# A change to a kernel

A Trainium2 kernel in raw Bass. Each change is traced through the code before it is run; then its result is given, and at the end why.

## The inputs

From the reference program:

~~~python
kernel_name = 'mk_flamingo_gated_d2_seqx_r8_daa9d4'
~~~

The reference program's inputs, by name, type and shape:

~~~text
x: float32 [16, 64, 256]
ctx_2048: float32 [16, 64, 256]
g_xattn: float32 [2]
g_ffn: float32 [2]
L0_xattn_ln_w: float32 [256]
L0_xattn_ln_b: float32 [256]
L0_xattn_wq: float32 [2048, 256]
L0_xattn_wq_scale: float32 []
L0_xattn_q_in_scale: float32 [256]
L0_xattn_wqx: float32 [2048, 256]
L0_xattn_wqx_scale: float32 []
L0_xattn_qx_in_scale: float32 [256]
L0_xattn_wk: float32 [1024, 256]
L0_xattn_wk_scale: float32 []
L0_xattn_k_in_scale: float32 [256]
L0_xattn_wv: float32 [1024, 256]
L0_xattn_wv_scale: float32 []
L0_xattn_v_in_scale: float32 [256]
L0_xattn_w_kv_x: float32 [2048, 256]
L0_xattn_qln_w: float32 [128]
L0_xattn_qln_b: float32 [128]
L0_xattn_kln_w: float32 [128]
L0_xattn_kln_b: float32 [128]
L0_xattn_qxln_w: float32 [128]
L0_xattn_qxln_b: float32 [128]
L0_xattn_kxln_w: float32 [128]
L0_xattn_kxln_b: float32 [128]
L0_xattn_wproj: float32 [256, 4096]
L0_xattn_proj_w_scale: float32 []
L0_xattn_proj_in_scale: float32 []
L0_xattn_proj_smooth: float32 [4096]
L0_ffn_router_w: float32 [32, 256]
L0_ffn_w_gate: float32 [32, 256, 96]
L0_ffn_w_up: float32 [32, 256, 96]
L0_ffn_w_down: float32 [32, 96, 256]
L1_xattn_gamma: float32 []
L1_ffn_gate_W_packed: int32 [2048, 128]
L1_ffn_gate_scales: float32 [2048, 8]
L1_ffn_up_W_packed: int32 [2048, 128]
L1_ffn_up_scales: float32 [2048, 8]
L1_ffn_down_W_packed: int32 [256, 1024]
L1_ffn_down_scales: float32 [256, 64]
~~~

## The kernel

This version passes the check below. Parts that the changes do not touch are left out, as marked.

~~~python
from contextlib import ExitStack
import numpy as np
import concourse.bass as bass
from concourse import mybir
ALU = mybir.AluOpType
ACT = mybir.ActivationFunctionType
AX = mybir.AxisListType
F32 = mybir.dt.float32
F32R = mybir.dt.float32r
BF16 = mybir.dt.bfloat16
U16 = mybir.dt.uint16
FP8 = mybir.dt.float8e4
I32 = mybir.dt.int32
P = 128
BATCH, SEQ, HID = 16, 64, 256
TOKENS = BATCH * SEQ
TILES = TOKENS // P
CH = HID // P
HEADS, GROUPS, HD = 16, 8, 128
HPG = HEADS // GROUPS
EPS = 1e-5
FP8_MAX = 448.0
V_LNW, V_LNB, V_IN, V_HLN, V_SMOOTH, V_SCALAR = 0, 2, 4, 12, 20, 52
S_WQ, S_WQX, S_WK, S_WV, S_PW, S_PI, S_GX0, S_GX1, S_GF0, S_GF1, S_GAMMA = range(V_SCALAR, V_SCALAR + 11)
N_VEC = V_SCALAR + 11
EXPERTS, EXPERT_ROWS = 32, 96
# ... lines 27 to 30 left out
def keep_busy(nc, k, bank, count):
    for _ in range(count):
        nc.tensor.matmul(k.ps[:, bank, :].rearrange("p (r n) -> p r n", r=4), k.ident[:],
                         k.ident[:].unsqueeze(1).broadcast_to([P, 4, P]), start=True, stop=True)
# ... lines 35 to 43 left out
def row_rstd(nc, pool, mv, rstd, half_neg, stats_in, s0, chain, c0, halves=(0, 1), twice=False):
    for f in halves:
        cols = slice(4 * f, 4 * f + 4)
        pool.wait_ge(stats_in, s0 + 8 * f + 8)
        nc.gpsimd.tensor_scalar(rstd[:, cols], mv[:, cols, 1], *((1.0 + EPS, EPS * EPS) if twice else (1.0, EPS)), ALU.mult, ALU.add
                                ).then_inc(chain, 1)
        pool.wait_ge(chain, c0 + 2 * f + 1)
        nc.gpsimd.tensor_tensor(rstd[:, cols], rstd[:, cols], half_neg[:, cols], ALU.pow).then_inc(chain, 1)
def row_scale(nc, dve, x, h, mv, rstd, rstd_in, d0, done, halves=(0, 1)):
    for n in range(4 * halves[0], 4 * halves[-1] + 4):
        if n % 4 == 0:
            dve.wait_ge(rstd_in, d0 + 2 * (n // 4) + 2)
        nc.vector.tensor_scalar(h[:, n, :], x[:, n, :], mv[:, n, 0:1], rstd[:, n:n + 1],
                                ALU.subtract, ALU.mult).then_inc(done, 1)
def round_to_fp8(nc, chain, y, e, out):
    chain(nc.vector.tensor_scalar(y, y, -FP8_MAX, FP8_MAX, ALU.max, ALU.min))
    chain(nc.vector.tensor_scalar(e.bitcast(U16), y.bitcast(U16), 0x7F80, None, ALU.bitwise_and))
    chain(nc.vector.tensor_scalar(e, e, 2.0 ** -6, 24.0, ALU.max, ALU.mult))
    chain(nc.vector.tensor_tensor(y, y, e, ALU.add))
    chain(nc.vector.tensor_tensor(out, y, e, ALU.subtract))
def gated_attention(nc, k, a):
    x, ident, vec, ps = k.x, k.ident, k.vec, k.ps
    with ExitStack() as st:
        sb = lambda name, shape, dt: st.enter_context(nc.sbuf_tensor(name, shape, dt))
        sem = lambda name: st.enter_context(nc.semaphore(name))
        ctx_in = sb("ctx_in", [P, CH, TOKENS], F32)
        h_rows = sb("h_rows", [P, TILES, HID], F32)
        stats = sb("stats", [P, TILES, 6], F32)
        mv = sb("mv", [P, TILES, 2], F32)
        row_std = sb("row_std", [P, TILES], F32)
# ... lines 74 to 77 left out
        xq = sb("xq", [P, 4, CH, TOKENS], F32R)
# ... lines 79 to 83 left out
        CENTRED = 6
        w_in = sb("w_in", [P, CH, NB * P], F32)
        w_mean = sb("w_mean", [P, CH, CENTRED], F32)
        wp_in = sb("wp_in", [P, 2 * HPG, HID], F32)
        wt_hi = sb("wt_hi", [P, 2, CH, NB * P], F32R)
        wt_lo = sb("wt_lo", [P, 2, CH, NB * P], F32R)
        wp_hi = sb("wp_hi", [P, 2 * HPG, HID], F32R)
        wp_lo = sb("wp_lo", [P, 2 * HPG, HID], F32R)
        qT = sb("qT", [P, 2, BATCH, HPG, SEQ], F32)
        kT = sb("kT", [P, 2, TOKENS], F32)
        v_rows = sb("v_rows", [P, 3, 4, 2 * HD], F32)
        qn = sb("qn", [P, 2, 6, HD], F32)
        square = sb("square", [P, 2, 6, HD], BF16)
        sumsq = sb("sumsq", [P, 2, 6], F32)
        rstd = sb("rstd6", [P, 2, 6], F32)
        mx = sb("mx", [P, 2, 8], F32)
        total = sb("total", [P, 2, 8], F32)
        probs = sb("probs", [P, 2, 8, SEQ], F32)
        pT = sb("pT", [P, 4, P], F32)
        y16 = scaled16[:].rearrange("p r c k n -> p r (c k n)")[:, :, 0:HPG * 512].rearrange("p r (h n) -> p r h n", h=HPG)
# ... lines 104 to 124 stand in the diff
                if g > 0:
                    sp.wait_ge(s["wt_lo_done"], CH * g)
                sp.dma_start(w_in[:], a["wt"][g]).then_inc(s["w_in"], 16)
            def load_output_weights(g):
                if g > 0:
                    sp.wait_ge(s["wp_lo_done"], g)
                sp.dma_start(wp_in[:], a["wp"][g]).then_inc(s["wp_in"], 16)
# ... lines 132 to 138 left out
            for g in range(1, GROUPS):
# ... lines 140 to 142 left out
        def _(pe):
            mm = nc.tensor.matmul
            def project(h, i):
                n, par = 4 * h + i, h // 2 % 2
                first, tokens = PROJ + 2 * (i % 2), slice((4 * (h % 2) + i) * P, (4 * (h % 2) + i) * P + P)
# ... lines 148 to 155 left out
                for bank, col, width, kind, wcol in ((0, 0, 256, 0, 0), (0, 256, 256, 1, 256), (1, 0, 128, 2, 512),
# ... lines 157 to 159 left out
                    else:
                        terms = [(xq[:, kind], wt_hi[:, par]), (xq[:, kind], wt_lo[:, par])]
                    steps = [(c, l, w) for c in range(CH) for l, w in terms]
                    for j, (c, left, w) in enumerate(steps):
                        last = mm(ps[:, first + bank, col:col + width], left[:, c, tokens], w[:, c, wcol:wcol + width],
                                  start=(j == 0), stop=(j == len(steps) - 1))
                last.then_inc(s["proj_ready"], 1)
            def turn_tile(h, i):
                n, bank = 4 * h + i, PROJ + 2 * (i % 2)
# ... lines 169 to 175 left out
            def scores(u, r):
                if 2 * u + r == 0:
                    pe.wait_ge(s["affine_done"], 4 * CH)
                if r == 0:
                    pe.wait_ge(s["tq_copied"], 2 * u + 2)
                    pe.wait_ge(s["tk_copied"], 4 * u + 4)
                if 2 * u + r > 0:
                    pe.wait_ge(s["shifted"], 2 * u + r)
                for b in range(8):
                    batch = 8 * (u % 2) + b
                    for head in range(HPG):
                        last = mm(ps[SEQ * head:SEQ * head + SEQ, S_BANK, b * SEQ:b * SEQ + SEQ], qT[:, r, batch, head, :],
                                  kT[:, r, batch * SEQ:batch * SEQ + SEQ], start=True, stop=True)
                last.then_inc(s["scores_ready"], 1)
            def turn_probs(u, r):
                pe.wait_ge(s["probs_ready"], 2 * u + r + 1)
                if 2 * u + r > 0:
                    pe.wait_ge(s["pt_copied"], 2 * u + r)
                for pair in range(4):
                    last = nc.tensor.transpose(ps[:, PT_BANK, pair * P:pair * P + P],
                                               probs[:, r, 2 * pair:2 * pair + 2, :].rearrange("p b t -> p (b t)"), ident[:])
                last.then_inc(s["pt_ready"], 1)
            def values(u, r):
# ... lines 199 to 213 stand in the diff
            def outputs(u):
                pe.wait_ge(s["catq_ready"], 2 * u + 2)
                pe.wait_ge(s["wp_lo_done"], u // 2 + 1)
                for j in range(2):
                    for q in range(2):
# ... lines 219 to 228 stand in the diff
                    project(h, 0)
                    project(h, 1)
                if is_unit(h - 2):
                    turn_probs(h - 2, 1)
                if is_unit(h - 1):
                    scores(h - 1, 0)
                if here:
                    turn_tile(h, 0)
                if is_unit(h - 2):
                    values(h - 2, 1)
                if is_unit(h - 1):
                    scores(h - 1, 1)
# ... lines 241 to 244 left out
                if is_unit(h - 1):
                    turn_probs(h - 1, 0)
                if is_unit(h - 2):
                    outputs(h - 2)
# ... lines 249 to 251 left out
                if is_unit(h - 1):
                    values(h - 1, 0)
            pe.wait_ge(s["ident_in"], 16)
            for q in range(4):
                pe.wait_ge(s["row_normed"], 2 * q + 2)
                for c in range(CH):
                    for t in range(2):
                        last = nc.tensor.transpose(ps[:, ROW_BANKS[q], c * 256 + t * P:c * 256 + t * P + P],
# ... lines 260 to 268 stand in the diff
                act.wait_ge(s["wt_centred"], CH * g + c + 1)
                for cols, kind in W_BLOCKS:
                    scale = 1.0 if kind is None else w_scale[:, CH * kind + c:CH * kind + c + 1]
                    last = nc.scalar.activation(wt_hi[:, g % 2, c, cols], w_in[:, c, cols], ACT.Copy, scale=scale)
                last.then_inc(s["wt_hi_done"], 1)
            def output_weights_high(g):
                act.wait_ge(s["wp_in"], 16 * g + 16)
                if g > 0:
                    act.wait_ge(s["out_ready"], 4 * g)
                nc.scalar.copy(wp_hi[:].rearrange("p f o -> p (f o)"), wp_in[:].rearrange("p f o -> p (f o)")
                               ).then_inc(s["wp_hi_done"], 1)
            def squares(h, i):
# ... lines 281 to 285 left out
                for j in range(6):
                    bank = PROJ + 2 * (i % 2) + j // 4
                    last = nc.scalar.activation(square[:, i % 2, j, :], ps[:, bank, (j % 4) * P:(j % 4) * P + P], ACT.Square,
                                                scale=float(HD) ** -0.5, accum_out=sumsq[:, i % 2, j:j + 1])
                last.then_inc(s["sq_done"], 1)
            def copy_values(h, i):
                if h >= 3:
                    act.wait_ge(s["pv_ready"], 4 * (h - 3) + 4)
                nc.scalar.copy(v_rows[:, h % 3, i, :], ps[:, PROJ + 2 * (i % 2) + 1, 256:512]).then_inc(s["v_copied"], 1)
            def keys(h, i):
                t = 4 * (h % 2) + i
                act.wait_ge(s["tk_ready"], 4 * h + i + 1)
                if i % 2:
                    for r in range(2):
                        nc.scalar.activation(qT[:, r, 2 * t:2 * t + 2].rearrange("p b h s -> p h b s"),
                                             ps[:, PROJ + 2, 256 * r:256 * r + 256].rearrange("p (h b s) -> p h b s", h=HPG, b=2),
                                             ACT.Identity, bias=vec[:, V_HLN + 2 * r + 1:V_HLN + 2 * r + 2],
                                             scale=vec[:, V_HLN + 2 * r:V_HLN + 2 * r + 1])
                for r in range(2):
                    last = nc.scalar.activation(kT[:, r, t * P:t * P + P], ps[:, PROJ + 2 * (i % 2) + 1, r * P:r * P + P],
                                                ACT.Identity, bias=vec[:, V_HLN + 5 + 2 * r:V_HLN + 6 + 2 * r],
                                                scale=vec[:, V_HLN + 4 + 2 * r:V_HLN + 5 + 2 * r])
                last.then_inc(s["tk_copied"], 1)
            def take(u, r):
                if u > 0:
                    act.wait_ge(s["catq_ready"], 2 * (u - 1) + r + 1)
# ... lines 312 to 318 stand in the diff
                    last.then_inc(s[f"cat_taken{r}"], 1)
            def exponent(u, r):
                act.wait_ge(s["shifted"], 2 * u + r + 1)
                nc.scalar.activation(probs[:, r], probs[:, r], ACT.Exp, scale=float(HD) ** -0.5).then_inc(s["exp_done"], 1)
            def probs_out(u, r):
                act.wait_ge(s["pt_ready"], 2 * u + r + 1)
                if 2 * u + r > 0:
                    act.wait_ge(s["pv_ready"], 4 * u + 2 * r)
                nc.scalar.copy(pT[:].rearrange("p q m -> p (q m)"), ps[:, PT_BANK, :]).then_inc(s["pt_copied"], 1)
            def step(h):
                g, here = h // 2, is_unit(h)
# ... lines 330 to 334 left out
                if is_unit(h - 2):
                    probs_out(h - 2, 1)
                if here:
                    keys(h, 0)
                if is_unit(h - 1):
                    exponent(h - 1, 0)
                if is_unit(h - 2):
                    take(h - 2, 1)
                if here:
                    keys(h, 1)
                if h % 2 == 1 and g + 1 < GROUPS:
                    weights_high(g + 1, 1)
                if h % 2 == 0 and h > 0 and g + 1 < GROUPS:
# ... lines 348 to 355 left out
                if is_unit(h - 1):
                    probs_out(h - 1, 0)
                    exponent(h - 1, 1)
# ... lines 359 to 363 left out
                if h % 2 == 1 and g < GROUPS:
                    output_weights_high(g)
                if is_unit(h - 1):
                    take(h - 1, 0)
            act.dma_start(vec[:], a["vec"]).then_inc(s["v_in"], 16)
            act.wait_ge(s["v_in"], 16)
            nc.scalar.activation(k.gain[:, :], vec[:, S_GX0:S_GF1 + 1], ACT.Tanh)
# ... lines 371 to 374 left out
            def scale_rows(q):
# ... lines 376 to 378 left out
                for c in range(CH):
                    nc.scalar.activation(lnT[:, c * 256:c * 256 + 256], ps[:, ROW_BANKS[q], c * 256:c * 256 + 256], ACT.Identity,
                                         bias=vec[:, V_LNB + c:V_LNB + c + 1], scale=vec[:, V_LNW + c:V_LNW + c + 1]
                                         ).then_inc(s["affine_done"], 1)
                if q >= 2:
                    act.wait_ge(s["quantised"], q - 1)
                for c in range(CH):
                    act.wait_ge(s["affine_done"], CH * q + c + 1)
# ... lines 387 to 399 stand in the diff
            nc.gpsimd.memset(k.half_neg[:], -0.5).then_inc(s["row_std_done"], 1)
            pool.wait_ge(s["row_std_done"], 1)
            row_rstd(nc, pool, mv, row_std, k.half_neg, s["stats_done"], 0, s["row_std_done"], 1, twice=True)
            nc.gpsimd.memset(acc[:], 0.0).then_inc(s["acc_zeroed"], 1)
            def rstd_of(h, i):
                n = 4 * h + i
# ... lines 406 to 408 left out
                nc.gpsimd.tensor_tensor(rstd[:, i % 2, :], sumsq[:, i % 2, :], k.eps[:, 0:6], ALU.add
# ... lines 410 to 413 left out
            def normalise_probs(u, r):
                pool.wait_ge(s["rtotal_done"], 2 * u + r + 1)
                nc.gpsimd.tensor_tensor(probs[:, r], probs[:, r], total[:, r, :].unsqueeze(2).broadcast_to([P, 8, SEQ]),
                                        ALU.mult).then_inc(s["probs_ready"], 1)
            def step(h):
                g, here = h // 2, is_unit(h)
                if here:
                    rstd_of(h, 0)
                    rstd_of(h, 1)
                if is_unit(h - 1):
                    normalise_probs(h - 1, 0)
                if here:
                    rstd_of(h, 2)
# ... lines 427 to 434 stand in the diff
                n = [0]
                def chain(ins):
                    n[0] += 1
                    if n[0] == 5:
                        ins.then_inc(s["quantised"], 1)
                    else:
# ... lines 441 to 445 left out
                round_to_fp8(nc, chain, scaled16[:, j % 2], power16[:], xq[:, :, :, j * 256:j * 256 + 256].rearrange("p k c n -> p c k n"))
            def sum_weights(g, c):
                if c == 0:
                    dve.wait_ge(s["w_in"], 16 * g + 16)
                nc.vector.tensor_reduce(w_mean[:, c, :], w_in[:, c, 0:CENTRED * P].rearrange("p (b d) -> p b d", b=CENTRED),
                                        AX.X, ALU.add).then_inc(s["wt_summed"], 1)
            def centre_weights(g, c):
                dve.wait_ge(s["wt_summed"], CH * g + c + 1)
                rows = w_in[:, c, 0:CENTRED * P].rearrange("p (b d) -> p b d", b=CENTRED)
                nc.vector.scalar_tensor_tensor(rows, w_mean[:, c, :].unsqueeze(2).broadcast_to([P, CENTRED, HD]), -1.0 / HD, rows,
                                               ALU.mult, ALU.add).then_inc(s["wt_centred"], 1)
            def weights_low(g, c):
                dve.wait_ge(s["wt_hi_done"], CH * g + c + 1)
                for cols, kind in W_BLOCKS:
                    low, high = wt_lo[:, g % 2, c, cols], wt_hi[:, g % 2, c, cols].bitcast(F32)
                    if kind is None:
                        last = nc.vector.tensor_tensor(low, w_in[:, c, cols], high, ALU.subtract)
                    else:
                        last = nc.vector.scalar_tensor_tensor(low, w_in[:, c, cols], w_scale[:, CH * kind + c:CH * kind + c + 1], high,
                                                              ALU.mult, ALU.subtract)
                last.then_inc(s["wt_lo_done"], 1)
            def output_weights_low(g):
                dve.wait_ge(s["wp_hi_done"], g + 1)
                nc.vector.tensor_tensor(wp_lo[:].rearrange("p f o -> p (f o)"), wp_in[:].rearrange("p f o -> p (f o)"),
                                        wp_hi[:].rearrange("p f o -> p (f o)").bitcast(F32), ALU.subtract).then_inc(s["wp_lo_done"], 1)
            def normalise(h, i):
                n, bank = 4 * h + i, PROJ + 2 * (i % 2)
# ... lines 473 to 475 left out
                nc.vector.tensor_tensor(qn[:, i % 2, 0:4, :], ps[:, bank, :].rearrange("p (h d) -> p h d", h=4),
                                        rstd[:, i % 2, 0:4].unsqueeze(2).broadcast_to([P, 4, HD]), ALU.mult)
                dve.wait_ge(s["v_copied"], n + 1)
                nc.vector.tensor_tensor(qn[:, i % 2, 4:6, :], ps[:, bank + 1, 0:256].rearrange("p (h d) -> p h d", h=2),
                                        rstd[:, i % 2, 4:6].unsqueeze(2).broadcast_to([P, 2, HD]), ALU.mult
                                        ).then_inc(s["normed"], 1)
            def queries(h, i):
                t = 4 * (h % 2) + i
                dve.wait_ge(s["tq_ready"], 4 * h + i + 1)
                for r in range(2):
                    last = nc.vector.tensor_scalar(qT[:, r, 2 * t:2 * t + 2].rearrange("p b h s -> p h b s"),
                                                   ps[:, PROJ + 2 * (i % 2), 256 * r:256 * r + 256].rearrange("p (h b s) -> p h b s", h=HPG, b=2),
                                                   vec[:, V_HLN + 2 * r:V_HLN + 2 * r + 1],
                                                   vec[:, V_HLN + 2 * r + 1:V_HLN + 2 * r + 2], ALU.mult, ALU.add)
                last.then_inc(s["tq_copied"], 1)
            def shift(u, r):
                dve.wait_ge(s["scores_ready"], 2 * u + r + 1)
                scores = ps[:, S_BANK, :].rearrange("p (b t) -> p b t", b=8)
                nc.vector.tensor_reduce(mx[:, r, :], scores, AX.X, ALU.max).then_inc(s["max_done"], 1)
                dve.wait_ge(s["max_done"], 2 * u + r + 1)
                if u > 0:
                    dve.wait_ge(s["pt_ready"], 2 * u + r - 1)
                nc.vector.tensor_tensor(probs[:, r], scores, mx[:, r, :].unsqueeze(2).broadcast_to([P, 8, SEQ]),
                                        ALU.subtract).then_inc(s["shifted"], 1)
            def totals(u, r):
                dve.wait_ge(s["exp_done"], 2 * u + r + 1)
                nc.vector.tensor_reduce(total[:, r, :], probs[:, r], AX.X, ALU.add).then_inc(s["total_done"], 1)
                dve.wait_ge(s["total_done"], 2 * u + r + 1)
# ... lines 504 to 510 stand in the diff
                    steps[0] += 1
                    if steps[0] == 5:
                        ins.then_inc(s["catq_ready"], 1)
# ... lines 514 to 525 stand in the diff
                if here:
                    normalise(h, 0)
                if is_unit(h - 1):
                    shift(h - 1, 0)
                if here:
                    normalise(h, 1)
                    queries(h, 0)
                if is_unit(h - 1):
                    totals(h - 1, 0)
# ... lines 535 to 542 left out
                if is_unit(h - 2):
                    quantise(h - 2, 1)
                if is_unit(h - 1):
                    shift(h - 1, 1)
                if here:
                    normalise(h, 2)
                if is_unit(h - 2):
                    add_outputs(h - 2, 0)
                if here:
                    normalise(h, 3)
                if is_unit(h - 2):
                    add_outputs(h - 2, 1)
                if here:
                    queries(h, 2)
                if ahead and h % 2 == 1:
# ... lines 558 to 570 stand in the diff
            nc.vector.reciprocal(r_in[:], vec[:, V_IN:V_IN + 8]).then_inc(s["params_ready"], 1)
            nc.vector.reciprocal(r_smooth[:], vec[:, V_SMOOTH:V_SMOOTH + 2 * HEADS].rearrange("p (a h) -> p a h", a=2)
                                 ).then_inc(s["params_ready"], 1)
            for t in range(4):
                nc.vector.tensor_scalar(w_scale[:, CH * t:CH * t + CH], vec[:, V_IN + CH * t:V_IN + CH * t + CH],
                                        vec[:, S_WQ + t:S_WQ + t + 1], None, ALU.mult).then_inc(s["params_ready"], 1)
# ... lines 577 to 580 left out
            quantise_rows(0)
            for c in range(CH):
                weights_low(0, c)
            for c in range(CH):
                dve.wait_ge(s["c_high"], c + 1)
                nc.vector.tensor_tensor(ctx_lo[:, c, :], ctx_in[:, c, :], ctx_hi[:, c, :].bitcast(F32), ALU.subtract
# ... lines 587 to 600 stand in the diff
        sem = lambda n: st.enter_context(nc.semaphore(name + n))
        self.nc, self.k, self.interleaved = nc, k, interleaved
        self.h = sb("h", [P, TILES, HID], F32)
        self.stats = sb("stats", [P, TILES, 6], F32)
        self.mv = sb("mv", [P, TILES, 2], F32)
        self.rstd = sb("rstd", [P, TILES], F32)
# ... lines 607 to 614 left out
    def vector_low(self, dve):
        nc, k = self.nc, self.k
        for j in range(2 * CH):
# ... lines 618 to 620 left out
            nc.vector.tensor_tensor(k.hT_lo[:, c, cols], k.ps[:, j, :], k.hT_hi[:, c, cols].bitcast(F32), ALU.subtract
                                    ).then_inc(self.low, 1)
    def tensor(self, pe):
        nc, k = self.nc, self.k
        for j in range(2 * CH):
            half, c = divmod(j, CH)
            if self.interleaved and j == CH:
                keep_busy(nc, k, 7, 2)
            pe.wait_ge(self.normed, 4 * half + 4)
            for t in range(4):
                rows = self.h[:, half * 4 + t, :]
                src = rows.rearrange("p (j c) -> p c j", c=CH)[:, c, :] if self.interleaved else rows[:, c * P:c * P + P]
                last = nc.tensor.transpose(k.ps[:, j, t * P:t * P + P], src, k.ident[:])
# ... lines 634 to 640 left out
C_HEADS, C_DIM, C_PARTS = 8, 8, 4
C_ROWS = C_DIM * C_PARTS
C_GROUP = P // C_ROWS
class Context:
    def __init__(self, nc, k, a, st):
        sb = lambda n, shape, dt: st.enter_context(nc.sbuf_tensor("context_" + n, shape, dt))
        self.nc, self.k, self.a = nc, k, a
        self.rows = sb("rows", [P, TILES, HID], F32)
# ... lines 649 to 654 left out
        self.mx = sb("mx", [P, CH, P], F32)
# ... lines 656 to 659 left out
    def sync(self, sp):
        a = self.a
        sp.dma_start(self.rows[:], a["ctx"].rearrange("b s d -> (b s) d").rearrange("(n p) d -> p n d", p=P)).then_inc(self.rows_in, 16)
# ... lines 663 to 676 left out
    def gpsimd(self, pool):
# ... lines 678 to 681 left out
        for par in range(2):
            for head in range(C_HEADS):
                col = 2 * C_DIM + head // 2 % 2
                nc.gpsimd.memset(self.vmask[:, par, :, head, col:col + 1], 1.0)
def split_high(copy, split, rows, first, last, done):
    for par in range(2):
        dst = split[0:64].rearrange("p (n b) f -> p n b f", b=2)[:, first:last, par]
        copy(dst, rows[64 * par:64 * par + 64, first:last]).then_inc(done, 1)
# ... lines 690 to 695 left out
class Router:
    def __init__(self, nc, k, a, st):
        sb = lambda n, shape, dt: st.enter_context(nc.sbuf_tensor("route_" + n, shape, dt))
# ... lines 699 to 707 left out
        self.col = sb("col", [P, TILES], F32)
# ... lines 709 to 714 left out
    def tensor_logits(self, pe):
        nc, k, E = self.nc, self.k, EXPERTS
        pe.wait_ge(self.split, 2)
        for n in range(TILES):
            steps = [(c, l, w) for c in range(CH) for l, w in ((k.hT_hi, self.r_hi), (k.hT_hi, self.r_lo), (k.hT_lo, self.r_hi))]
# ... lines 720 to 730 left out
    def scalar_exponent(self, act):
        act.wait_ge(self.shifted, 1)
# ... lines 733 to 736 left out
    def vector_split(self, dve):
# ... lines 738 to 742 left out
        nc.vector.tensor_tensor(self.r_lo[:], self.r_rows[:], self.r_hi[:].bitcast(F32), ALU.subtract).then_inc(self.split, 1)
    def vector_choose(self, dve):
        nc, probs, rest, top, col, parts, step = self.nc, self.probs, self.rest, self.top, self.col, self.parts, self.chain_step
# ... lines 746 to 748 left out
        def chain(ins):
# ... lines 750 to 754 left out
        nc.vector.tensor_tensor(probs[:], logits, over(col[:]), ALU.subtract).then_inc(self.shifted, 1)
# ... lines 756 to 777 left out
class FourBitWeights:
    WALL = 6 * 2 * P
    def __init__(self, nc, k, a, st):
        sb = lambda n, shape, dt: st.enter_context(nc.sbuf_tensor("ffn_" + n, shape, dt))
# ... lines 782 to 790 left out
        self.values = sb("values", [P, 3, HID], U16)
# ... lines 792 to 799 left out
    def unpack(self, dve, j, b, part, free):
        nc, s, n = self.nc, self.s, [0]
        def chain(ins):
# ... lines 803 to 822 left out
    def vector_stats_ahead(self, dve, x_done):
        dve.wait_ge(x_done, TILES // 2)
# ... lines 825 to 840 left out
def gated_mlp(nc, k, a, name, moe, gain):
    NBLK = 3 if moe else 2
    STEPS = 8
    WG, WD = NBLK * P, NBLK * HID
    WALL = 2 * CH * WG + WD
    ps, x, ident = k.ps, k.x, k.ident
    func = ACT.Silu if moe else ACT.Gelu_apprx_tanh
    G_BANK, U_BANK, R_BANK, OUT = 0, 1, 2, 4
    with ExitStack() as st:
        sb = lambda n, shape, dt: st.enter_context(nc.sbuf_tensor(name + n, shape, dt))
# ... lines 851 to 872 left out
        def _(sp):
# ... lines 874 to 891 left out
            if not moe:
# ... lines 893 to 896 left out
                sp.wait_ge(s["stored"], 16 * (TILES // 2))
# ... lines 898 to 918 left out
        def _(pe):
            mm = nc.tensor.matmul
# ... lines 921 to 925 left out
            def half_block(j, b, blk, half, first=False):
# ... lines 927 to 930 left out
                for sem_free, sem_ready, bank, base in (("act_done", "g_ready", G_BANK, 0), (used, "u_ready", U_BANK, CH * WG)):
                    if not first:
                        pe.wait_ge(s[sem_free], v)
                    steps = [(c, w, h) for c in range(CH) for w, h in ((w_hi, k.hT_hi), (w_lo, k.hT_hi), (w_hi, k.hT_lo))]
                    for n, (c, w, h) in enumerate(steps):
                        col = base + c * WG + blk * P
# ... lines 937 to 949 left out
            def down(j, b, blk, half):
                v = 2 * NBLK * (2 * j + b) + 2 * blk + half
                pe.wait_ge(s["in_lo_done"], v + 1)
                for o in range(CH):
                    for w, h in ((w_hi, in_hi), (w_lo, in_hi), (w_hi, in_lo)):
                        col = 2 * CH * WG + blk * HID + o * P
# ... lines 956 to 958 left out
            def steps(j, first):
# ... lines 960 to 985 left out
        def _(act):
# ... lines 987 to 1006 left out
            def steps(j, first):
# ... lines 1008 to 1041 left out
        def _(dve):
            def unit(j, b, blk, half, first):
# ... lines 1044 to 1048 left out
                if moe:
                    nc.vector.tensor_tensor(act_g[:, half, :], act_g[:, half, :], ps[:, U_BANK, :], ALU.mult).then_inc(s["gated"], 1)
                    dve.wait_ge(s["gated"], v + 1)
                    dve.wait_ge(s["r_ready"], v + 1)
                    nc.vector.tensor_tensor(inner[:, half, :], act_g[:, half, :], ps[:, R_BANK, :], ALU.mult).then_inc(s["inner_done"], 1)
                else:
                    nc.vector.tensor_tensor(inner[:, half, :], act_g[:, half, :], ps[:, U_BANK, :], ALU.mult).then_inc(s["inner_done"], 1)
# ... lines 1056 to 1058 left out
            def steps(j, first):
# ... lines 1060 to 1084 left out
            for q in range(TILES // 2):
                dve.wait_ge(s["turned"], q + 1)
                rows = x[:, 2 * q:2 * q + 2, :].rearrange("p t o -> p (t o)")
# ... lines 1088 to 1093 left out
        sb = lambda n, shape, dt: st.enter_context(nc.sbuf_tensor("moe_" + n, shape, dt))
# ... lines 1095 to 1100 left out
        sb = lambda n, shape, dt: st.enter_context(nc.sbuf_tensor("ffn_" + n, shape, dt))
# ... lines 1102 to 1106 left out
def channel_attention(nc, k, a):
    x, ident, vec, ps = k.x, k.ident, k.vec, k.ps
    k.late_stack = ExitStack()
    k.ffn = FourBitWeights(nc, k, a, k.late_stack)
    with ExitStack() as st:
        sb = lambda name, shape, dt: st.enter_context(nc.sbuf_tensor("ca_" + name, shape, dt))
        sem = lambda name: st.enter_context(nc.semaphore("ca_" + name))
        gain = sb("gain", [P, 1], F32)
# ... lines 1115 to 1120 left out
        spread, minus, mx, vmask = k.context.spread, k.context.minus, k.context.mx, k.context.vmask
# ... lines 1122 to 1156 left out
        def _(pe):
            mm = nc.tensor.matmul
# ... lines 1159 to 1170 left out
            def row_scores(b, pair):
                n = a_use(b, pair)
                if pair % 2 == 0:
                    pe.wait_ge(s["b_taken"], b_use["rows", b, pair // 2] + 1)
                if n >= 2:
                    pe.wait_ge(s["a_taken"], n - 1)
                for qt in range(CH):
                    for e in range(2):
                        group, rows = cut(2 * pair + e)
                        last = mm(ps[:, A_BANK + 2 * (n % 2) + e, qt * HID:qt * HID + HID], qk_rows[rows, b % 3, group, 0, qt * P:qt * P + P],
                                  qk_rows[rows, b % 3, group, 1, :], start=True, stop=True)
                last.then_inc(s["a_ready"], 1)
            def turn_maxima(b):
                n = a_use(b, TURN)
                pe.wait_ge(s["a_taken"], n)
                for qt in range(CH):
                    last = nc.tensor.transpose(ps[:, A_BANK + 2 * (n % 2), qt * P:qt * P + P], mx[:, qt, :], ident[:])
                last.then_inc(s["a_ready"], 1)
            def column_scores(b, pair):
                n = b_use["head", b, 2 * pair]
                if pair == 0:
                    pe.wait_ge(s["a_taken"], a_use(b, TURN) + 1)
                pe.wait_ge(s["b_taken"], n - 1)
                for e in range(2):
                    group, rows = cut(2 * pair + e)
                    mm(ps[:, B_BANK + (n + e) % 3, :].rearrange("p (c n) -> p c n", c=CH), minus[rows, group, :],
                       mT[rows, b % 2, :].unsqueeze(1).broadcast_to([C_ROWS, CH, HID]), start=True, stop=False)
                for c in range(CH):
                    for e in range(2):
                        group, rows = cut(2 * pair + e)
                        last = mm(ps[:, B_BANK + (n + e) % 3, c * HID:c * HID + HID], qk_rows[rows, b % 3, group, 1, c * P:c * P + P],
                                  qk_rows[rows, b % 3, group, 0, :], start=False, stop=(c == CH - 1))
                        if c == CH - 1:
                            last.then_inc(s["b_ready"], 1)
            def weigh(b, turn):
                pe.wait_ge(s["b_taken"], b_use["head", b, 4 * turn + 3] + 1)
                if turn == 0:
                    pe.wait_ge(s["values_set"], b + 1)
                    if b > 0:
                        pe.wait_ge(s["out_taken"], b)
                for c in range(CH):
                    for quarter in range(4):
                        t, e = divmod(quarter, 2)
                        last = mm(ps[32 * quarter:32 * quarter + 32, OUT_BANK, 0:HID], vmask[:, b % 2, c, 2 * turn + t + 4 * e, :],
                                  probs[:, 4 * turn + quarter, c * HID:c * HID + HID],
                                  start=(turn == 0 and c == 0), stop=(turn == 1 and c == CH - 1))
                last.then_inc(s["pv_done"], 1)
            keep_busy(nc, k, OUT_BANK, 5)
# ... lines 1219 to 1225 left out
            for pair in range(2, PAIRS):
                row_scores(0, pair)
                keep_busy(nc, k, OUT_BANK, 1)
            turn_maxima(0)
            row_scores(1, 0)
            for b in range(BATCH):
                if b + 2 < BATCH:
                    replicate(b + 2, 0)
# ... lines 1234 to 1244 stand in the diff
                if b + 2 < BATCH:
                    replicate(b + 2, 1)
                weigh(b, 0)
                if b + 1 < BATCH:
                    turn_maxima(b + 1)
                if b + 2 < BATCH:
                    row_scores(b + 2, 0)
                column_scores(b, 3)
            weigh(BATCH - 1, 1)
        @block.scalar
        def _(act):
            def take_rows(b, group):
                n = b_use["rows", b, group]
                act.wait_ge(s["b_ready"], n + 1)
                nc.scalar.copy(qk_rows[:, b % 3, group].rearrange("p w n -> p (w n)"), ps[:, B_BANK + n % 3, :]).then_inc(s["b_taken"], 1)
            def exponent(b, head):
                n = b_use["head", b, head]
                act.wait_ge(s["b_ready"], n + 1)
                if b > 0 and head % 4 == 0:
                    act.wait_ge(s["pv_done"], 2 * (b - 1) + head // 4 + 1)
                nc.scalar.activation(probs[:, head, :], ps[:, B_BANK + n % 3, :], ACT.Exp, scale=float(C_DIM) ** -0.5
                                     ).then_inc(s["b_taken"], 1)
# ... lines 1267 to 1272 left out
            for b in range(BATCH):
                if b + 2 < BATCH:
                    take_rows(b + 2, 0)
                for head in range(6):
                    exponent(b, head)
                if b + 2 < BATCH:
                    take_rows(b + 2, 1)
                for head in range(6, C_HEADS):
                    exponent(b, head)
            k.ffn.scalar_ahead(act)
        @block.gpsimd
        def _(pool):
            def values(b):
                if b >= 2:
                    pool.wait_ge(s["pv_done"], 2 * (b - 1))
                flat = vmask[:, b % 2].rearrange("p c h m -> p c (h m)")
                for head in range(C_HEADS):
                    col = head * C_ROWS + head // 2 % 2 * C_DIM
                    src = cT[:, :, 64 * b + head * C_DIM:64 * b + head * C_DIM + C_DIM]
                    last = nc.gpsimd.tensor_copy(flat[:, :, col:col + C_DIM], src)
                last.then_inc(s["values_set"], 1)
            row_rstd(nc, pool, mv, rstd, k.half_neg, s["stats_done"], 0, s["rstd_step"], 0)
            pool.wait_ge(k.context.turned_in, 16)
            values(0)
            values(1)
            pool.wait_ge(s["row_normed"], TILES)
            for par in range(2):
                pool.wait_ge(*((s["values_set"], 2) if par == 0 else (s["rest_high"], 1)))
                dst = split[0:64].rearrange("p (n b) f -> p n b f", b=2)[:, FIRST_TILES:TILES, par]
                nc.gpsimd.tensor_copy(dst, h[64 * par:64 * par + 64, FIRST_TILES:TILES]).then_inc(s["rest_high"], 1)
# ... lines 1303 to 1307 left out
        def _(dve):
# ... lines 1309 to 1327 left out
            def scale_values(b):
                dve.wait_ge(s["inverted"], b + 1)
                to = slice(64 * (b % 2), 64 * (b % 2) + 64)
                for t in range(2):
                    rows = slice(64 * t, 64 * t + 64)
                    dst = weighed[to, :].rearrange("p (b r t d) -> p t b r d", r=2, t=2, d=C_DIM)[:, t]
                    src = turned[rows, :].rearrange("p (b h r d) -> p h b r d", h=2, r=2, d=C_DIM)[:, 0]
# ... lines 1335 to 1341 left out
            def add_values(i):
                dve.wait_ge(s["turned_back"], i + 1)
                nc.vector.tensor_tensor(x[:, i, :], x[:, i, :], part[:], ALU.add).then_inc(s["weighed"], 1)
            row_stats(nc, dve, x, stats, mv, s["stats_done"], 0)
            nc.vector.tensor_scalar(gain[:], vec[:, S_GAMMA:S_GAMMA + 1], k.gain[:, 1:2], None, ALU.mult).then_inc(s["gain_ready"], 1)
# ... lines 1347 to 1385 left out
def build(nc, a, out, stages):
    k = Core()
    k.out = out
    with ExitStack() as ctx:
        sb = lambda name, shape, dt: ctx.enter_context(nc.sbuf_tensor(name, shape, dt))
        k.x = sb("x_rows", [P, TILES, HID], F32)
        k.ident = sb("ident", [P, P], F32)
        k.vec = sb("vec", [P, N_VEC], F32)
        k.gain = sb("gain", [P, 4], F32)
        k.eps = sb("eps", [P, 8], F32)
        k.half_neg = sb("half_neg", [P, 8], F32)
        k.ps = ctx.enter_context(nc.psum_tensor("ps", [P, 8, 512], F32))
        for stage in stages:
            stage(nc, k, a)
def pack_vectors(v):
    col = lambda n: np.ascontiguousarray(np.asarray(v[n]).reshape(-1, P).T)
# ... lines 1402 to 1411 left out
def lay_out(inputs):
# ... lines 1413 to 1437 left out
    rows = np.arange(EXPERTS * EXPERT_ROWS) // EXPERT_ROWS
# ... lines 1439 to 1458 left out
~~~

## The check

Each version is built for the chip and then run in the instruction-level simulator with its race detector on. The run must end, and the outputs must be finite and agree with the reference within bounds. A version can fail by a data race, a semaphore race, a deadlock, NaN or inf, wrong values, a read of memory that it has not written, or a refusal by the build. The simulator fills memory that was never written with NaN and refuses most reads of bytes that still belong to an earlier tile.

## Change 1, to the kernel above

~~~diff
--- before.py
+++ after.py
@@ -104,21 +104,30 @@
         e16 = power16[:].rearrange("p c k n -> p (c k n)")[:, 0:HPG * 512].rearrange("p (h n) -> p h n", h=HPG)
         catq = sb("catq", [P, 2, HPG, 512], F32R)
         acc = sb("acc", [P, TILES, HID], F32)
+        out_scale = sb("out_scale", [P, 1], F32)
         names = ("x_in0", "x_in1", "c_in", "v_in", "ident_in", "stats_done", "row_std_done", "row_normed", "c_high",
                  "c_low", "params_ready", "rows_turned", "affine_done", "scaled", "x_round", "quantised",
                  "w_in", "wp_in", "wt_summed", "wt_centred", "wt_hi_done", "wt_lo_done", "wp_hi_done", "wp_lo_done",
                  "proj_ready", "sq_done", "rstd_step", "rstd_ready", "normed", "v_copied", "tq_ready", "tk_ready",
                  "tq_copied", "tk_copied", "scores_ready", "max_done", "shifted", "exp_done", "total_done",
                  "rtotal_done", "probs_ready", "pt_ready", "pt_copied", "pv_ready", "cat_taken0", "cat_taken1", "round_step", "catq_ready",
-                 "out_ready", "out_added", "acc_zeroed", "fin_step")
+                 "out_ready", "out_added", "acc_zeroed", "fin_step", "acc_scaled", "last_ready")
         s = {n: sem("g_" + n) for n in names}
         block = st.enter_context(nc.Block())
         PROJ, S_BANK, PT_BANK, CAT_BANK = 0, 4, 5, 6
         ROW_BANKS = (4, 5, 6, 7)
         UNITS = 2 * GROUPS
         W_BLOCKS = ((slice(0, 256), 0), (slice(256, 512), 1), (slice(512, 640), 2), (slice(640, 896), None), (slice(896, 1024), 3))
+        LAST = UNITS - 1
+        LAST_BANKS = (4, 5, 2, 3)
         def is_unit(u):
             return 0 <= u < UNITS
+        def cat_bank(u, r):
+            return PROJ + 2 if (u, r) == (LAST, 0) else CAT_BANK
+        def out_bank(u):
+            return PROJ if u == LAST - 1 else CAT_BANK
+        def catq_of(u):
+            return xq[:, 0].rearrange("p r (h n) -> p r h n", h=HPG) if u == LAST else catq
         @block.sync
         def _(sp):
             def load_weights(g):
@@ -199,15 +208,17 @@
                 pe.wait_ge(s["pt_copied"], 2 * u + r + 1)
                 if r == 0:
                     pe.wait_ge(s["v_copied"], 4 * u + 4)
-                    if u > 0:
+                    if 0 < u < LAST:
                         pe.wait_ge(s["out_added"], 2 * u)
+                elif u < LAST:
+                    pe.wait_ge(s["cat_taken0"], 2 * u + 2)
                 else:
-                    pe.wait_ge(s["cat_taken0"], 2 * u + 2)
+                    pe.wait_ge(s["cat_taken1"], 2 * u)
                 col = (1 - r) * HD
                 for pair in range(4):
                     for b in range(2):
                         rows = slice(64 * b, 64 * b + 64)
-                        last = mm(ps[:, CAT_BANK + b, pair * P:pair * P + P], v_rows[rows, u % 3, pair, col:col + HD],
+                        last = mm(ps[:, cat_bank(u, r) + b, pair * P:pair * P + P], v_rows[rows, u % 3, pair, col:col + HD],
                                   pT[rows, pair, :], start=True, stop=True)
                         if pair == 3:
                             last.then_inc(s["pv_ready"], 1)
@@ -219,10 +230,35 @@
                         t = 2 * j + q
                         steps = [(f, w) for f in range(2 * HPG) for w in (wp_hi, wp_lo)]
                         for n, (f, w) in enumerate(steps):
-                            last = mm(ps[:, CAT_BANK + j, q * HID:q * HID + HID],
+                            last = mm(ps[:, out_bank(u) + j, q * HID:q * HID + HID],
                                       catq[:, f // HPG, f % HPG, t * P:t * P + P], w[:, f, :],
                                       start=(n == 0), stop=(n == len(steps) - 1))
                     last.then_inc(s["out_ready"], 1)
+            def last_outputs(r):
+                pe.wait_ge(s["catq_ready"], 2 * LAST + r + 1)
+                if r == 0:
+                    pe.wait_ge(s["wp_lo_done"], GROUPS)
+                    pe.wait_ge(s["shifted"], 2 * UNITS)
+                    pe.wait_ge(s["pt_copied"], 2 * UNITS)
+                for t in range(4):
+                    steps = [(h, w) for h in range(HPG) for w in (wp_hi, wp_lo)]
+                    for n, (h, w) in enumerate(steps):
+                        last = mm(ps[:, LAST_BANKS[t], 0:HID], catq_of(LAST)[:, r, h, t * P:t * P + P], w[:, HPG * r + h, :],
+                                  start=(r == 0 and n == 0), stop=(r == 1 and n == len(steps) - 1))
+                    if r == 1:
+                        last.then_inc(s["last_ready"], 1)
+            def tail():
+                scores(LAST, 0)
+                turn_probs(LAST - 1, 1)
+                scores(LAST, 1)
+                values(LAST - 1, 1)
+                turn_probs(LAST, 0)
+                values(LAST, 0)
+                turn_probs(LAST, 1)
+                values(LAST, 1)
+                outputs(LAST - 1)
+                last_outputs(0)
+                last_outputs(1)
             def step(h):
                 here = is_unit(h)
                 if here:
@@ -260,9 +296,10 @@
                                                    h_rows[:, 2 * q + t, c * P:c * P + P], ident[:])
                 last.then_inc(s["rows_turned"], 1)
             pe.wait_ge(s["c_low"], CH)
-            for h in range(UNITS + 2):
+            for h in range(UNITS):
                 step(h)
-            keep_busy(nc, k, 2, 3)
+            tail()
+            keep_busy(nc, k, 0, 3)
         @block.scalar
         def _(act):
             def weights_high(g, c):
@@ -312,7 +349,7 @@
                 for j in range(2):
                     act.wait_ge(s["pv_ready"], 4 * u + 2 * r + j + 1)
                     dst = y16[:, r].rearrange("p h (q b s) -> p b q h s", q=4, b=2)[:, j]
-                    src = ps[:, CAT_BANK + j, :].rearrange("p (q h s) -> p q h s", q=4, h=HPG)
+                    src = ps[:, cat_bank(u, r) + j, :].rearrange("p (q h s) -> p q h s", q=4, h=HPG)
                     for h in range(HPG):
                         head = HPG * (u // 2) + h
                         last = nc.scalar.activation(dst[:, :, h, :], src[:, :, h, :], ACT.Copy, scale=r_smooth[:, r, head:head + 1])
@@ -387,13 +424,23 @@
                     for t in range(4):
                         nc.scalar.activation(scaled16[:, q % 2, c, t, :], lnT[:, c * 256:c * 256 + 256], ACT.Copy,
                                              scale=r_in[:, CH * t + c:CH * t + c + 1]).then_inc(s["scaled"], 1)
+            def tail():
+                exponent(LAST, 0)
+                probs_out(LAST - 1, 1)
+                take(LAST - 1, 1)
+                exponent(LAST, 1)
+                probs_out(LAST, 0)
+                take(LAST, 0)
+                probs_out(LAST, 1)
+                take(LAST, 1)
             scale_rows(0)
             for c in range(CH):
                 weights_high(0, c)
             scale_rows(1)
             scale_rows(2)
-            for h in range(UNITS + 2):
+            for h in range(UNITS):
                 step(h)
+            tail()
         @block.gpsimd
         def _(pool):
             nc.gpsimd.memset(k.eps[:], EPS)
@@ -427,8 +474,17 @@
                     rstd_of(h, 3)
                 if is_unit(h - 1):
                     normalise_probs(h - 1, 1)
-            for h in range(UNITS + 1):
+            def tail():
+                g = GROUPS - 1
+                pool.wait_ge(s["wp_hi_done"], g + 1)
+                for f in range(2 * HPG):
+                    last = nc.gpsimd.tensor_tensor(wp_lo[:, f, :], wp_in[:, f, :], wp_hi[:, f, :].bitcast(F32), ALU.subtract)
+                last.then_inc(s["wp_lo_done"], 1)
+                normalise_probs(LAST, 0)
+                normalise_probs(LAST, 1)
+            for h in range(UNITS):
                 step(h)
+            tail()
         @block.vector
         def _(dve):
             def quantise_rows(j):
@@ -504,7 +560,7 @@
                 nc.vector.reciprocal(total[:, r, :], total[:, r, :]).then_inc(s["rtotal_done"], 1)
             def quantise(u, r):
                 dve.wait_ge(s[f"cat_taken{r}"], 2 * u + 2)
-                if u > 0:
+                if 0 < u < LAST:
                     dve.wait_ge(s["out_ready"], 2 * u)
                 steps = [0]
                 def chain(ins):
@@ -514,12 +570,41 @@
                     else:
                         ins.then_inc(s["round_step"], 1)
                         dve.wait_ge(s["round_step"], 4 * (2 * u + r) + steps[0])
-                round_to_fp8(nc, chain, y16[:, r], e16, catq[:, r])
+                round_to_fp8(nc, chain, y16[:, r], e16, catq_of(u)[:, r])
             def add_outputs(u, j):
                 dve.wait_ge(s["out_ready"], 2 * u + j + 1)
                 at = 4 * (u % 2) + 2 * j
                 rows = acc[:, at:at + 2, :].rearrange("p t o -> p (t o)")
-                nc.vector.tensor_tensor(rows, rows, ps[:, CAT_BANK + j, :], ALU.add).then_inc(s["out_added"], 1)
+                nc.vector.tensor_tensor(rows, rows, ps[:, out_bank(u) + j, :], ALU.add).then_inc(s["out_added"], 1)
+            def add_to_rows(first, count):
+                rows = x[:, first:first + count, :].rearrange("p t o -> p (t o)")
+                nc.vector.scalar_tensor_tensor(rows, acc[:, first:first + count, :].rearrange("p t o -> p (t o)"), out_scale[:, 0:1],
+                                               rows, ALU.mult, ALU.add).then_inc(s["acc_scaled"], 1)
+            def tail():
+                half = TILES // 2
+                totals(LAST - 1, 1)
+                nc.vector.tensor_scalar(out_scale[:], vec[:, S_PW:S_PW + 1], vec[:, S_PI:S_PI + 1], k.gain[:, 0:1],
+                                        ALU.mult, ALU.mult).then_inc(s["fin_step"], 1)
+                shift(LAST, 0)
+                dve.wait_ge(s["fin_step"], 1)
+                dve.wait_ge(s["out_added"], 2 * (LAST - 1))
+                add_to_rows(half, half)
+                totals(LAST, 0)
+                shift(LAST, 1)
+                quantise(LAST - 1, 0)
+                totals(LAST, 1)
+                quantise(LAST - 1, 1)
+                quantise(LAST, 0)
+                quantise(LAST, 1)
+                for j in range(2):
+                    add_outputs(LAST - 1, j)
+                dve.wait_ge(s["out_added"], 2 * LAST)
+                add_to_rows(0, half)
+                dve.wait_ge(s["acc_scaled"], 2)
+                for t in range(half):
+                    dve.wait_ge(s["last_ready"], t + 1)
+                    nc.vector.scalar_tensor_tensor(x[:, half + t, :], ps[:, LAST_BANKS[t], 0:HID], out_scale[:, 0:1], x[:, half + t, :],
+                                                   ALU.mult, ALU.add)
             def step(h):
                 g, here = h // 2, is_unit(h)
                 ahead = g + 1 < GROUPS
@@ -558,13 +643,13 @@
                     weights_low(g + 1, 1)
                 if ahead and h % 2 == 0:
                     centre_weights(g + 1, 1)
-                if h % 2 == 1 and g < GROUPS:
+                if h % 2 == 1 and h < LAST:
                     output_weights_low(g)
-                if is_unit(h - 1):
+                if is_unit(h - 1) and h < LAST:
                     totals(h - 1, 1)
                 if h == 0:
                     quantise_rows(3)
-                if is_unit(h - 1):
+                if is_unit(h - 1) and h < LAST:
                     quantise(h - 1, 0)
             row_stats(nc, dve, x, stats, mv, s["stats_done"], 0, ready=lambda n: (s[f"x_in{n // 4}"], 16))
             dve.wait_ge(s["v_in"], 16)
@@ -587,14 +672,9 @@
                                         ).then_inc(s["c_low"], 1)
             quantise_rows(1)
             dve.wait_ge(s["acc_zeroed"], 1)
-            for h in range(UNITS + 2):
+            for h in range(UNITS):
                 step(h)
-            nc.vector.tensor_scalar(mx[:, 0, 0:1], vec[:, S_PW:S_PW + 1], vec[:, S_PI:S_PI + 1], k.gain[:, 0:1],
-                                    ALU.mult, ALU.mult).then_inc(s["fin_step"], 1)
-            dve.wait_ge(s["fin_step"], 1)
-            dve.wait_ge(s["out_added"], 4 * GROUPS)
-            nc.vector.scalar_tensor_tensor(x[:].rearrange("p t o -> p (t o)"), acc[:].rearrange("p t o -> p (t o)"),
-                                           mx[:, 0, 0:1], x[:].rearrange("p t o -> p (t o)"), ALU.mult, ALU.add)
+            tail()
 class TurnedNorm:
     def __init__(self, nc, k, st, name, interleaved):
         sb = lambda n, shape, dt: st.enter_context(nc.sbuf_tensor(name + n, shape, dt))
@@ -1234,11 +1314,11 @@
                 if b + 1 < BATCH:
                     row_scores(b + 1, 1)
                 column_scores(b, 0)
+                if b > 0:
+                    weigh(b - 1, 1)
                 if b + 1 < BATCH:
                     row_scores(b + 1, 2)
                 column_scores(b, 1)
-                if b > 0:
-                    weigh(b - 1, 1)
                 if b + 1 < BATCH:
                     row_scores(b + 1, 3)
                 column_scores(b, 2)
~~~

### Trace

1. Inventory, in the diff's order.
 - Names: adds `out_scale` [P,1], the semaphores `acc_scaled` and `last_ready`, `LAST`=15, `LAST_BANKS`=(4,5,2,3), and helpers choosing PSUM banks and the `catq` buffer.
 - `values`: new waits, and the bank comes from `cat_bank`.
 - `outputs`: bank from `out_bank`. New PE `last_outputs` and `tail`.
 - PE loop: ends at `UNITS`, then `tail()`, then `keep_busy(nc, k, 0, 3)` in place of bank 2.
 - ACT: `take` reads `cat_bank`; new `tail`.
 - Pool: `tail` computes the last `wp_lo`, then the last two `normalise_probs`.
 - DVE: `quantise`, `add_outputs`, the new `add_to_rows` and `tail`; step guards `h < LAST`; the final scale block is removed.
 - Channel attention: `weigh(b - 1, 1)` moves ahead of `row_scores(b + 1, 2)`.

2. Do the counts survive the handover at h=15? Near its end PE step 15 runs `turn_probs(14,0)`, then `outputs(13)`, and last `values(14,0)`. `values(14,0)` waits `out_added` 28, which `add_outputs(13,1)` gives. The tail's `scores(15,0)` waits `shifted` 30 (`shift(14,1)` in DVE step 15), `tq_copied` 32 and `tk_copied` 64. For units 0, 7 and 15 the formulas 2u+2 and 4u+4 give 2/4, 16/32 and 32/64, matching two increments and four increments per unit.

3. Does the tail deadlock? DVE `totals(14,1)` needs `exp_done` 30, from ACT step 15. Pool's `normalise_probs(14,1)` then raises `probs_ready` to 30, so `turn_probs(14,1)` runs. `shift(15,0)` needs `scores_ready` 31 and `pt_ready` 29. ACT `exponent(15,0)` gives `exp_done` 31; `probs_out(14,1)` needs `pt_ready` 30 and `pv_ready` 58. `take(14,1)` needs `catq_ready` 28 and `pv_ready` 60. `shift(15,1)` needs `scores_ready` 32 and `pt_ready` 30. `quantise(14,0)` needs `cat_taken0` 30 and `out_ready` 28. `exponent(15,1)` waits `shifted` 32, and `take(15,0)` waits `catq_ready` 29. No wait points back at something later, so the chain runs to its end.

4. Is the last `wp_lo` safe on Pool? It waits `wp_hi_done` 8. ACT's `output_weights_high(7)` waits `out_ready` 28, so `outputs(13)` has finished reading the old `wp_lo`. The seven DVE increments (h=1..13) precede this, because `outputs(13)` itself waited `wp_lo_done` 7. The operands are SBUF tensors, which GpSimd may touch. That order also removes a mixed-increment race on `wp_lo_done`.

5. Are banks 2,3 free for `values(15,0)`? Their projection readers are behind `tq_copied` 32, `tk_copied` 64 and `v_copied` 64, all waited for on PE. `values(15,1)` uses banks 6,7 after `cat_taken1` 30, which is `take(14,1)`. Nothing remains open in those banks.

6. `outputs(14)` uses banks 0,1, also released by those waits. It waits `catq_ready` 30 and `wp_lo_done` 8. `last_outputs(0)` waits `catq_ready` 31, which follows `take(15,0)` out of banks 2,3; `shifted` 32 frees bank 4 and `pt_copied` 32 frees bank 5. Each t has its own bank, with `start` only at r=0, n=0, so no group clears another's bits.

7. Does `catq_of(15)` collide with projection reads of `xq[:, 0]`? Its [P,2,1024] splits to [P,2,2,512], as needed. `quantise(15,0)` waits `cat_taken0` 32, reached through PE work after the last projection. `catq` itself keeps unit 14's data, so `quantise(15)` does not overwrite what `outputs(14)` reads.

8. Final sums: unit 15 is the only odd unit left out of `acc`, so rows 4..7 are complete at `out_added` 28, which is the wait before `add_to_rows(4,4)`. Rows 0..3 wait for 30. The last reads of `LAST_BANKS` wait `last_ready` 1 to 4, and `acc_scaled` 2 orders the rows. `out_scale` is written by the DVE and read behind `fin_step` 1.

9. What does `keep_busy(nc, k, 0, 3)` touch? Its body writes `ps[:, bank, :]`, all 512 columns of bank 0, three times, with `start=True` and no wait. Bank 0 holds `outputs(14)`, j=0, because `out_bank(14)` is `PROJ`=0. Its reader is `add_outputs(LAST - 1, 0)`: `rows, rows, ps[:, out_bank(u) + j, :]`. Does anything make PE wait for that read?

10. The DVE tail order is `quantise(LAST, 0)`, `quantise(LAST, 1)`, then `add_outputs(14, 0)` and `(14, 1)`. The latest DVE event that PE waits for is `pe.wait_ge(s["catq_ready"], 2 * LAST + r + 1)` at r=1, value 32, raised by the fifth operation of `quantise(15,1)`. That comes before the read of bank 0. `add_outputs(14,0)` raises `out_added` to 29; PE's last wait on that semaphore was 28, in `values(14,0)`, and the new `values` skips it for u=15. `last_ready` runs the other way, from PE to DVE.

11. After `catq_ready` 32, PE therefore issues 16 matmuls and then the three `keep_busy` writes, while the DVE independently reads bank 0. The 16 matmuls make it likely that the read comes first in time, but that is no ordering. The Trainium skill's PSUM page says that a TensorE write and a VectorE read on one bank and quadrant must be guarded by semaphore, and that the hardware does not arbitrate. The suspicion holds: a write and a read of the same bytes without an edge. The old call hit bank 2, whose readers were long finished.

12. Remaining: in channel attention, `weigh(b-1,1)` needs `b_taken` for head 7 of b-1. Its scores were issued by `column_scores(b-1,3)` in the preceding iteration, and ACT takes that head before the heads of b. Moving it earlier raises `pv_done` sooner for `exponent(b,4)`. It closes.

13. Weighing: counts, last-unit banks, buffers and the moved `weigh` hold. The one fault is the closing `keep_busy` on bank 0 against `add_outputs(14,0)`, unordered on every schedule. The values would probably still come out right by timing, so the forecast is that the race detector reports a PSUM data race first.

Verdict before the run: it fails with a data race (chance of passing: 7 in 100).

### Result

The version failed with a data race.

~~~text
PsumBankConflict: PSUM bank conflict (core 0): PE WRITE(ps) and the earlier DVE READ(ps) both use PSUM bank 0, partitions 0-31, and nothing orders them: the earlier instruction is DVE instruction #682 and engine PE is only synchronized with DVE instructions through #681.
Prior Instruction I-7007 : DVE TensorTensor wait:S[g_out_ready]>=29 out=[dt.float32@acc_set:[[2048, 128], [1, 512]]] in=[dt.float32@acc_set:[[2048, 128], [1, 512]], dt.float32@ps_set:[[4096, 128], [1, 512]]] op=AluOpType.add  update:S[g_out_added]++1
Current Instruction I-3719 :  PE Matmult out=[dt.float32@ps_set:[[4096, 128], [1, 512]]] in=[dt.float32@ident_set:[[128, 128], [0, 4], [1, 128]], dt.float32@ident_set:[[128, 128], [1, 128]]] start_tensor_calc=True stop_tensor_calc=True tile_size=(128, 128) tile_position=(0, 0) 
~~~

## Trying a fix

Steps 9 to 11 found this: PE's bank 0 write is `keep_busy(nc, k, 0, 3)`. DVE #682, waiting `g_out_ready` 29, is `add_outputs(14, 0)`; #681 raised `catq_ready` 32. The filler needs a bank already read by then: `CAT_BANK`, behind `cat_taken1` 32.

~~~diff
--- before.py
+++ after.py
@@ -300,5 +300,5 @@
                 step(h)
             tail()
-            keep_busy(nc, k, 0, 3)
+            keep_busy(nc, k, CAT_BANK, 3)
         @block.scalar
         def _(act):
~~~

Bank 6 last holds `values(15, 1)`, read by `take(15, 1)`. `quantise(15, 1)` waits `cat_taken1` 32 before raising `catq_ready` to 32, and PE waits for that in `last_outputs(1)`. Banks 0 to 5 still await tail reads, so they stay untouched. No count or wait changes, so no deadlock is added. The remaining risk is a second fault hidden behind the first, in the last sums or the moved `weigh`; the recount of both found none. Chance of passing: 88 in 100.

The patched version passed the check.

The pass confirms that no other fault stopped the rest of change 1 in this check. The patch cures the fault: the filler writes a bank whose last read PE already has ordered before it, and no wait, overlap or part of the change is given up. `CAT_BANK + 1` has the same last reader and would serve too. No hunk was tested alone, and the patched version was not run on a chip.

## Why change 1 failed

The deciding rule comes from the message and from the Trainium skill's PSUM page: two engines on one bank and quadrant need a semaphore between them, and the 16 matmuls of `last_outputs(1)` give none.

Before the change the filler used bank 2, which held no output sum.

A chip is exposed too: it does not arbitrate; an overlap raises `PSUM_COLLISION`, and a late read sees overwritten sums. How often timing allows it is not run.

The trace in hindsight. The forecast was right, and by the true cause. Steps 9 and 10 decided it, and both hold. Step 11's 16 matmuls recount as 4 tiles × 2 heads × 2 weights.

The patched version's pass settles, for the check, the doubts closed in steps 2 to 8 and 12: the tail's waits, the Pool `wp_lo`, the reuse of `xq`, `LAST_BANKS` and the earlier `weigh(b - 1, 1)`. Step 2 names the order of PE step 15 across lines 249 to 251, which are left out. Step 11's guess that the read likely comes first in time was not tested on a chip.

To carry over. When results or a filler move to other PSUM banks, recheck every filler matmul that writes to a bank without a wait of its own, whether it writes the whole bank or part of it: find the bank's last reader and the semaphore by which TensorE has seen that read finish, not an instruction before it.
